# A change to a kernel

A Trainium2 kernel in raw Bass. Each change is traced through the code before it is run; then its result is given, and at the end why.

## The kernel

This version passes the check below. Parts that the changes do not touch are left out, as marked.

~~~python
import concourse.bass as bass
from concourse import mybir
from contextlib import ExitStack
def flamingo_gated_block(nc, x_d, ctx_d, gx_d, gf_d, wg_d, wu_d, wd_d, didx_d, out_d):
    nc.disable_value_cache = True
    f32, f16, bf16, i32 = mybir.dt.float32, mybir.dt.float16, mybir.dt.bfloat16, mybir.dt.int32
    ALU = mybir.AluOpType
    ACT = mybir.ActivationFunctionType
    AX = mybir.AxisListType
    B, S, D = x_d.shape
    SK = ctx_d.shape[1]
    I = wg_d.shape[0]
    P = 128
    H = 16
    HD = D // H
    SCALE = HD ** -0.5
    MASKED = -10000.0
    QT = S // P
    NG, GH = 4, 4
    NEAR = SK - S
    NF = 9
    FL = NEAR // NF
    NT = NF + QT
    KT = [(FL * t, FL) for t in range(NF)] + [(NEAR + P * i, P) for i in range(QT)]
    ST = 3 * HD + 1
    IT = I // P
    DC = D // P
    GC = 4
    CW = I // GC
    FP8_MAX = 448.0
    EXP_BITS = 0x7F800000
    MIN_EXP, ROUND = 2.0 ** -6, 1.5 * 2.0 ** 20
    NEG = -1.0e30
    EPS = 1e-5
    VW = 2 * HD + 1
    LAG = 4
    MAX_AT = 7
    UNITS = GH * NT
    CH = 52
    on_dve = [n % 2 == 1 and (n // UNITS == NG - 1 or not MAX_AT <= n % UNITS < MAX_AT + CH // 2)
              for n in range(NG * UNITS)]
    low_at = [sum(on_dve[m] == on_dve[n] for m in range(n + 1)) for n in range(NG * UNITS)]
    DVE_LOW = sum(on_dve)
    POOL_LOW = NG * UNITS - DVE_LOW
# ... lines 45 to 47 left out
        for qt in range(QT):
# ... lines 49 to 52 left out
    with ExitStack() as ctx:
        def sb(name, shape, dt=f32):
            return ctx.enter_context(nc.sbuf_tensor(name, shape, dt))
        def sem(name):
            return ctx.enter_context(nc.semaphore(name))
        idf = sb("idf", [P, P])
        idh = sb("idh", [P, P], f16)
        idb = sb("idb", [P, P], bf16)
# ... lines 61 to 70 left out
        wgu = sb("wgu", [P, DC, 2 * I], bf16)
        wdn = sb("wdn", [P, IT, D], bf16)
        wsb = sb("wsb", [P, 2 * I])
        wdb = sb("wdb", [P, D])
        xs = sb("xs", [P, QT, D])
        ctxt = sb("ctxt", [P, NT, D])
        vst = sb("vst", [P, NT, H, VW], f16)
        kTh = sb("kTh", [P, NG, SK], f16)
        kTl = sb("kTl", [P, NG, SK], f16)
        qTh = sb("qTh", [P, NG, S], f16)
        qTl = sb("qTl", [P, NG, S], f16)
        kst = [sb(f"kst{i}", [ST, GH, SK], f16) for i in range(2)]
        qst = [sb(f"qst{i}", [ST, GH, S], f16) for i in range(2)]
        suf = sb("suf", [P, QT, D])
        NP, NL = 6, 4
        pr = sb("pr", [P, NP, S])
# ... lines 87 to 90 left out
        mv = sb("mv", [P, QT, 2])
        ve = sb("ve", [P, QT])
        rstd = sb("rstd", [P, QT])
        mch = sb("mch", [P, GH, QT, 4])
# ... lines 95 to 99 left out
        den = sb("den", [P, 3, QT])
        qtT = prl[:, 0:3, :].bitcast(bf16).rearrange("p a b -> p (a b)")[:, 0:IT * P].rearrange("p (c n) -> p c n", c=IT)
        qxT = sb("qxT", [P, DC, P], bf16)
        scs = sb("scs", [P, 2, 8])
        sc = scs[:, 0, :]
        qx = pr[:, 2, :].bitcast(bf16).rearrange("p (n d) -> p n d", n=2)
        flat = ctxt[:, :, :].rearrange("p t d -> p (t d)")
        t_g, t_u, t_v, t_m = (flat[:, i * I:(i + 1) * I] for i in range(4))
        t_q = flat[:, 4 * I:4 * I + I // 2].bitcast(bf16)
        NR = 6
        prf = pr[:, :, :].rearrange("p n s -> p (n s)")
        wring = [pr[:, i, :] for i in range(NR)]
        wdt = [prf[:, i * 3 * D:i * 3 * D + I] for i in range(2)]
        w_v, w_m = (t_v, t_u), (t_m, t_g)
        suff = suf[:, :, :].rearrange("p t d -> p (t d)")
# ... lines 115 to 117 left out
        def weight_job(j):
            if j < 2 * IT:
                rows, n = wring[j % NR], D
            else:
                rows, n = wdt[j % 2], I
            return rows, w_v[j % 2][:, 0:n], w_m[j % 2][:, 0:n], w_q[j % 2][:, 0:n]
        ps = ctx.enter_context(nc.psum_tensor("ps", [P, 8, 512], f32))
        def bank16(n, dt):
            return ps[:, n, :].bitcast(dt)
        consts, gin, idx_in = sem("consts"), sem("gin"), sem("idx_in")
        gate_mm, gate_th = sem("gate_mm"), sem("gate_th")
        wrow_in = [sem(f"wrow_in{i}") for i in range(NR)]
        wscale_ready, w_added, wdn_in = sem("wscale_ready"), sem("w_added"), [sem("wdn_in0"), sem("wdn_in1")]
        wq_ready, wT_mm, wT_sb, wrow_used, diag_ready = (sem(n) for n in ("wq_ready", "wT_mm", "wT_sb", "wrow_used", "diag_ready"))
        dve_s = sem("dve_s")
        x_in, ctx_in = sem("x_in"), sem("ctx_in")
        var_ready, rstd_ready = sem("var_ready"), sem("rstd_ready")
        xl_ready, tp_mm, hi_done, lo_done = sem("xl_ready"), sem("tp_mm"), sem("hi_done"), sem("lo_done")
        vh_done, low_pool, low_dve = sem("vh_done"), sem("low_pool"), sem("low_dve")
        vst_done, suf_mm, suf_done = sem("vst_done"), sem("suf_mm"), sem("suf_done")
        stk = [[sem(f"stk{i}_{r}") for r in range(GH)] for i in range(2)]
        mx_mm, mx_red, m_ready, mT_mm, mrow_ready = (sem(n) for n in ("mx_mm", "mx_red", "m_ready", "mT_mm", "mrow_ready"))
        mrow_in = [sem("mrow_in0"), sem("mrow_in1")]
        w_done, qk_mm, ex_done, pv_done = sem("w_done"), sem("qk_mm"), sem("ex_done"), sem("pv_done")
        o_ev, o_tr, o_done = sem("o_ev"), sem("o_tr"), sem("o_done")
        qx_ready, qxT_mm, qxT_sb = sem("qx_ready"), sem("qxT_mm"), sem("qxT_sb")
        gu_mm, g_sc, th_done, gu_used = sem("gu_mm"), sem("g_sc"), sem("th_done"), sem("gu_used")
        qx_added, qt_added, t_ready, tv_scaled = sem("qx_added"), sem("qt_added"), sem("t_ready"), sem("tv_scaled")
        qt_ready, qtT_mm, qtT_sb, dn_mm = sem("qt_ready"), sem("qtT_mm"), sem("qtT_sb"), sem("dn_mm")
        y_done, out_st = sem("y_done"), sem("out_st")
        NTP = QT + NT
        STK = 6 * 16
        XT = QT * 16
        NJ = 2 * IT + DC
        block = ctx.enter_context(nc.Block())
        def put_shift(sp, b, g):
            sp.wait_ge(mrow_ready, b * NG + g + 1)
            for hh in range(GH):
                sp.dma_start(qst[g % 2][ST - 1:ST, hh, :], mrow[hh:hh + 1, g % 2, :]).then_inc(mrow_in[g % 2], 16)
        def put_stacks(sp, b, g):
            if g >= 2:
                sp.wait_ge(pv_done, b * NG * UNITS + (g - 1) * UNITS)
            for r in range(GH):
                rows = slice(HD * r, HD * r + HD)
                for part, (kp, qp) in enumerate(((kTh, qTh), (kTl, qTh), (kTh, qTl))):
                    to = slice(HD * part, HD * part + HD)
                    sp.dma_start(qst[g % 2][to, r, :], qp[rows, g, :]).then_inc(stk[g % 2][r], 16)
                    sp.dma_start(kst[g % 2][to, r, :], kp[rows, g, :]).then_inc(stk[g % 2][r], 16)
        @block.sync
        def _(sp):
            sp.dma_start(idx[:, :], didx_d.rearrange("(p t) -> p t", t=IT)).then_inc(idx_in, 16)
            sp.dma_start(gates[0:1, 0:1], gx_d.rearrange("(a n) -> a n", a=1)).then_inc(gin, 16)
            sp.dma_start(gates[0:1, 1:2], gf_d.rearrange("(a n) -> a n", a=1)).then_inc(gin, 16)
            for o in range(DC):
                sp.wait_ge(wrow_used, 2 * IT + max(0, o - 1))
                sp.dma_start(wdt[o % 2], wd_d[o * P:(o + 1) * P, :]).then_inc(wdn_in[o % 2], 16)
            sp.wait_ge(wT_sb, NJ)
            with sp.Fori(0, B) as b:
                sp.dma_start(xs[:, :, :], x_d[b].rearrange("(t p) d -> p t d", p=P)).then_inc(x_in, 16)
                sp.dma_start(ctxt[0:FL, 0:NF, :], ctx_d[b, 0:NEAR, :].rearrange("(t p) d -> p t d", p=FL)).then_inc(ctx_in, 16)
                sp.dma_start(ctxt[:, NF:NT, :], ctx_d[b, NEAR:SK, :].rearrange("(t p) d -> p t d", p=P)).then_inc(ctx_in, 16)
                sp.wait_ge(hi_done, b * NTP + NTP)
                sp.wait_ge(lo_done, b * NTP + NTP)
                put_stacks(sp, b, 0)
                put_stacks(sp, b, 1)
                put_shift(sp, b, 0)
                put_shift(sp, b, 1)
                for g in range(2, NG):
                    put_stacks(sp, b, g)
                    put_shift(sp, b, g)
                for qt in range(QT):
                    sp.wait_ge(y_done, b * QT + qt + 1)
                    sp.dma_start(out_d[b, qt * P:(qt + 1) * P, :], xs[:, qt, :]).then_inc(out_st, 16)
                sp.wait_ge(out_st, b * XT + XT)
                sp.nop(nofuse=True)
        def gather_rows(j):
            nc.gpsimd.indirect_dma_start(
                out=wring[j % NR], out_offset=None, in_=(wg_d if j % 2 == 0 else wu_d)[:, :],
                in_offset=bass.IndirectOffsetOnAxis(ap=idx[:, j // 2:j // 2 + 1], axis=0)).then_inc(wrow_in[j % NR], 16)
        @block.gpsimd
        def _(pool):
            nc.gpsimd.memset(idf[:, :], 0.0).then_inc(consts, 1)
            pool.wait_ge(consts, 1)
            nc.gpsimd.memset(onesf[:, :], 1.0).then_inc(consts, 1)
            pool.wait_ge(consts, 2)
            nc.gpsimd.memset(maskT[:, :], 0.0).then_inc(consts, 1)
            pool.wait_ge(consts, 3)
            nc.gpsimd.memset(floor[:, :, :], MASKED / SCALE).then_inc(consts, 1)
            pool.wait_ge(consts, 4)
            nc.gpsimd.memset(cneg[:, :], MASKED).then_inc(consts, 1)
            pool.wait_ge(consts, 5)
            nc.gpsimd.memset(half[:, :], -0.5).then_inc(consts, 1)
            pool.wait_ge(consts, 6)
            nc.gpsimd.memset(vst[:, :, :, 2 * HD:VW], 1.0).then_inc(consts, 1)
            pool.wait_ge(consts, 7)
            nc.gpsimd.memset(kst[0][ST - 1:ST, :, :], 1.0).then_inc(consts, 1)
            pool.wait_ge(consts, 8)
            nc.gpsimd.memset(kst[1][ST - 1:ST, :, :], 1.0).then_inc(consts, 1)
            pool.wait_ge(consts, 9)
            nc.gpsimd.memset(mch[:, :, :, :], -3.0e38).then_inc(consts, 1)
            pool.wait_ge(consts, 10)
            nc.gpsimd.iota(count[:, :], [[-P, QT]], base=S - 1, channel_multiplier=-1,
                           allow_small_or_imprecise_dtypes=True).then_inc(consts, 1)
            pool.wait_ge(consts, 11)
            nc.gpsimd.affine_select(out=idf[:, :], in_=idf[:, :], compare_op=ALU.not_equal, fill=1.0, base=0,
                                    pattern=[[-1, P]], channel_multiplier=1).then_inc(consts, 1)
            pool.wait_ge(consts, 12)
            nc.gpsimd.affine_select(out=maskT[:, :], in_=maskT[:, :], compare_op=ALU.is_ge, fill=NEG, base=0,
                                    pattern=[[1, P]], channel_multiplier=-1).then_inc(consts, 1)
            pool.wait_ge(consts, 13)
            nc.gpsimd.affine_select(out=later[:, :], in_=onesf[:, :], compare_op=ALU.is_gt, fill=0.0, base=0,
                                    pattern=[[-1, P]], channel_multiplier=1).then_inc(consts, 1)
            pool.wait_ge(consts, 14)
            nc.gpsimd.affine_select(out=floor[:, :, :], in_=floor[:, :, :], compare_op=ALU.is_gt, fill=-3.0e38,
                                    base=S - 1, pattern=[[0, GH], [-P, QT]], channel_multiplier=-1).then_inc(consts, 1)
            pool.wait_ge(consts, 15)
            nc.gpsimd.tensor_copy(idh[:, :], idf[:, :]).then_inc(consts, 1)
            pool.wait_ge(consts, 16)
            nc.gpsimd.tensor_copy(idb[:, :], idf[:, :]).then_inc(consts, 1)
            pool.wait_ge(consts, 17)
            pool.wait_ge(idx_in, 16)
            for j in range(NR):
                gather_rows(j)
            for j in range(NJ):
                _, v, m, q = weight_job(j)
                pool.wait_ge(w_added, j + 1)
                if j >= 2:
                    pool.wait_ge(wT_mm, j - 1)
                nc.gpsimd.tensor_tensor(q, v, m, ALU.subtract).then_inc(wq_ready, 1)
                if j + NR < 2 * IT:
                    pool.wait_ge(wrow_used, j + 1)
                    gather_rows(j + NR)
            with pool.Fori(0, B) as b:
                pool.wait_ge(var_ready, 2 * b + 1)
                nc.gpsimd.tensor_tensor(rstd[:, :], ve[:, :], half[:, :], ALU.pow).then_inc(rstd_ready, 1)
                for t, (k0, kn) in enumerate(KT):
                    pool.wait_ge(vh_done, b * NT + t + 1)
                    nc.gpsimd.tensor_tensor(vst[0:kn, t, :, HD:2 * HD],
                                            ctxt[0:kn, t, :].rearrange("p (h d) -> p h d", h=H),
                                            vst[0:kn, t, :, 0:HD], ALU.subtract).then_inc(vst_done, 1)
                for n in range(NG * UNITS):
                    if on_dve[n]:
                        continue
                    t = n % NT
                    q0 = max(0, t - NF) * P
                    kn = KT[t][1]
                    if n >= NL:
                        pool.wait_ge(pv_done, b * NG * UNITS + n - NL + 1)
                    pool.wait_ge(ex_done, b * NG * UNITS + n + 1)
                    nc.gpsimd.tensor_tensor(prl[0:kn, n % NL, q0:S], pr[0:kn, n % NP, q0:S], prh[0:kn, n % NP, q0:S],
                                            ALU.subtract).then_inc(low_pool, 1)
                pool.wait_ge(var_ready, 2 * b + 2)
                nc.gpsimd.tensor_tensor(rstd[:, :], ve[:, :], half[:, :], ALU.pow).then_inc(rstd_ready, 1)
                for qt in range(QT + 1):
                    if qt < QT:
                        pool.wait_ge(qx_added, b * QT + qt + 1)
                        if qt >= 2:
                            pool.wait_ge(qxT_mm, b * QT + qt - 1)
                        nc.gpsimd.tensor_tensor(qx[:, qt % 2, :], pr[:, 1, :], pr[:, 3, :], ALU.subtract).then_inc(qx_ready, 1)
                    if qt >= 1:
                        pool.wait_ge(qt_added, b * QT + qt)
                        if qt >= 2:
                            pool.wait_ge(qtT_mm, b * QT + qt - 1)
                        nc.gpsimd.tensor_tensor(t_q, t_v, t_m, ALU.subtract).then_inc(qt_ready, 1)
        def weight_scale(act, j):
            rows, v, m, q = weight_job(j)
            act.wait_ge(wscale_ready, j + 1)
            if j >= 2:
                act.wait_ge(wq_ready, j - 1)
            nc.scalar.activation(v, rows, ACT.Copy, scale=wsc[:, j % 2, 2:3]).then_inc(wrow_used, 1)
            if j >= 2:
                act.wait_ge(wT_mm, j - 1)
            nc.scalar.activation(diag[j % 2], idf[:, :], ACT.Copy, scale=wsc[:, j % 2, 1:2]).then_inc(diag_ready, 1)
        def weight_keep(act, j):
            act.wait_ge(wT_mm, j + 1)
# ... lines 293 to 297 left out
            else:
# ... lines 299 to 301 left out
                nc.scalar.copy(wdn[:, 8:IT, o * P:(o + 1) * P],
                               bank16(7 - 2 * (j % 2), bf16)[:, 0:(IT - 8) * P].rearrange("p (c n) -> p c n", n=P))
                nc.scalar.copy(wdb[:, o * P:(o + 1) * P], ps[:, j % 2, 0:P]).then_inc(wT_sb, 1)
        def act_shift(act, b, g):
            act.wait_ge(m_ready, b * NG + g + 1)
            nc.scalar.activation(w[:, g % 2, :, :], m16[:, g % 2, :, :], ACT.Exp, bias=cneg[:, 0:1],
                                 scale=SCALE).then_inc(w_done, 1)
            act.wait_ge(mT_mm, b * NG + g + 1)
            if g >= 2:
                act.wait_ge(mrow_in[g % 2], b * 2 * GH * 16 + (g // 2) * GH * 16)
            nc.scalar.copy(mrow[:, g % 2, :], bank16(7, f16)[0:GH, 0:S]).then_inc(mrow_ready, 1)
        def act_out(act, b, h):
            act.wait_ge(pv_done, b * NG * UNITS + (h + 1) * NT)
            if h >= 1:
                act.wait_ge(o_tr, b * H + h)
            nc.scalar.copy(oT[:, :], ps[0:VW, 2 + h % 2, :]).then_inc(o_ev, 1)
        def turn_rows(act, b, qt):
            act.wait_ge(qxT_mm, b * QT + qt + 1)
            if qt >= 1:
                act.wait_ge(gu_mm, b * QT * GC + qt * GC)
            nc.scalar.copy(qxT[:, :, :], bank16(5, bf16)[:, 0:D].rearrange("p (c n) -> p c n", c=DC)).then_inc(qxT_sb, 1)
        def turn_hidden(act, b, qt):
            act.wait_ge(qtT_mm, b * QT + qt + 1)
            if qt >= 1:
                act.wait_ge(dn_mm, b * QT + qt)
            nc.scalar.copy(qtT[:, 0:8, :], bank16(6, bf16).rearrange("p (c n) -> p c n", c=8))
            nc.scalar.copy(qtT[:, 8:IT, :],
                           bank16(7, bf16)[:, 0:(IT - 8) * P].rearrange("p (c n) -> p c n", n=P)).then_inc(qtT_sb, 1)
        @block.scalar
        def _(act):
            act.wait_ge(consts, 17)
            act.wait_ge(gate_mm, 1)
            nc.scalar.activation(tg[:, :], ps[:, 3, 0:2], ACT.Tanh).then_inc(gate_th, 1)
            for j in range(NJ + 1):
                if j < NJ:
                    weight_scale(act, j)
                if j >= 1:
                    weight_keep(act, j - 1)
            with act.Fori(0, B) as b:
                for i in range(NTP):
                    act.wait_ge(tp_mm, b * NTP + i + 1)
                    src = ps[:, 6 + i % 2, :].rearrange("p (g n) -> p g n", g=NG)
                    if i < QT:
                        nc.scalar.copy(qTh[:, :, i * P:(i + 1) * P], src).then_inc(hi_done, 1)
                    else:
                        k0, kn = KT[i - QT]
                        nc.scalar.copy(kTh[:, :, k0:k0 + kn], src[:, :, 0:kn]).then_inc(hi_done, 1)
                for t, (k0, kn) in enumerate(KT):
                    nc.scalar.copy(vst[0:kn, t, :, 0:HD],
                                   ctxt[0:kn, t, :].rearrange("p (h d) -> p h d", h=H)).then_inc(vh_done, 1)
                for qt in range(QT):
                    act.wait_ge(suf_mm, b * QT + qt + 1)
                    nc.scalar.copy(suf[:, qt, :], ps[:, 2 + qt % 2, :]).then_inc(suf_done, 1)
                act_shift(act, b, 0)
                for g in range(NG):
                    for u in range(UNITS):
                        hh, t = divmod(u, NT)
                        q0 = max(0, t - NF) * P
                        kn = KT[t][1]
                        n = g * UNITS + u
                        act.wait_ge(qk_mm, b * NG * UNITS + n + 1)
                        if n >= NP:
                            act.wait_ge(pv_done, b * NG * UNITS + n - NP + 1)
                        nc.scalar.activation(pr[0:kn, n % NP, q0:S], ps[0:kn, n % 2, q0:S], ACT.Exp,
                                             scale=SCALE).then_inc(ex_done, 1)
                        if u == MAX_AT + CH // 2 + 2 and g + 1 < NG:
                            act_shift(act, b, g + 1)
                        if t == LAG and n >= NT:
                            act_out(act, b, g * GH + hh - 1)
                act_out(act, b, H - 1)
                turn_rows(act, b, 0)
                for qt in range(QT):
                    for c in range(GC):
                        n = qt * GC + c
                        act.wait_ge(g_sc, b * QT * GC + n + 1)
                        if qt >= 1 and c == 0:
                            act.wait_ge(qt_ready, b * QT + qt)
                        nc.scalar.activation(t_v[:, c * CW:(c + 1) * CW], t_g[:, c * CW:(c + 1) * CW], ACT.Tanh,
                                             scale=0.5).then_inc(th_done, 1)
                    if qt >= 1:
                        turn_hidden(act, b, qt - 1)
                    if qt + 1 < QT:
                        turn_rows(act, b, qt + 1)
                    act.wait_ge(t_ready, b * QT + qt + 1)
                    nc.scalar.activation(t_v, t_v, ACT.Copy, scale=scs[:, qt % 2, 6:7]).then_inc(tv_scaled, 1)
                turn_hidden(act, b, QT - 1)
        def max_chunk(pe, b, g, j):
            hh, qt, c, k0, k1 = chunks[j]
            n = g * CH + j
            if j % (CH // GH) == 0:
                pe.wait_ge(stk[g % 2][hh], b * 2 * STK + (g // 2 + 1) * STK)
            if n >= 2:
                pe.wait_ge(mx_red, b * NG * CH + n - 1)
            bank = 4 + n % 2
            d0 = NEAR + P * qt
            lo, hi = max(k0, d0), min(k1, d0 + P)
            last = nc.tensor.matmul(ps[:, bank, 0:k1 - k0], qst[g % 2][0:ST - 1, hh, qt * P:(qt + 1) * P],
                                    kst[g % 2][0:ST - 1, hh, k0:k1], start=True, stop=(hi <= lo))
            if hi > lo:
                last = nc.tensor.matmul(ps[:, bank, lo - k0:hi - k0], maskT[:, :], idb[:, lo - d0:hi - d0],
                                        start=False, stop=True)
            last.then_inc(mx_mm, 1)
        def shift_rows(pe, b, g):
            pe.wait_ge(m_ready, b * NG + g + 1)
            for qt in range(QT):
                last = nc.tensor.transpose(bank16(7, f16)[0:GH, qt * P:(qt + 1) * P], m16[:, g % 2, :, qt], idh[:, :])
            last.then_inc(mT_mm, 1)
        def score_unit(pe, b, g, u):
            hh, t = divmod(u, NT)
            k0, kn = KT[t]
            n = g * UNITS + u
            q0 = max(0, t - NF) * P
            if n >= 2:
                pe.wait_ge(ex_done, b * NG * UNITS + n - 1)
            last = nc.tensor.matmul(ps[0:kn, n % 2, q0:S], kst[g % 2][:, hh, k0:k0 + kn], qst[g % 2][:, hh, q0:S],
                                    start=True, stop=(t < NF))
            if t >= NF:
                last = nc.tensor.matmul(ps[:, n % 2, q0:q0 + P], idb[:, :], maskT[:, :], start=False, stop=True)
            last.then_inc(qk_mm, 1)
# ... lines 421 to 436 left out
        def turn_out(pe, b, h):
            pe.wait_ge(o_ev, b * H + h + 1)
            if h >= 1:
                pe.wait_ge(o_done, b * H + h)
            pe.nop(nofuse=True)
            for qt in range(QT):
                last = nc.tensor.transpose(ps[:, 6, qt * VW:(qt + 1) * VW],
                                           oT[:, qt * P:(qt + 1) * P], idf[0:VW, 0:VW])
            last.then_inc(o_tr, 1)
        def ffn_turn(pe, b, qt):
            pe.wait_ge(qx_ready, b * QT + qt + 1)
            if qt >= 1:
                pe.wait_ge(qxT_sb, b * QT + qt)
            for c in range(DC):
                last = nc.tensor.transpose(bank16(5, bf16)[:, c * P:(c + 1) * P], qx[:, qt % 2, c * P:(c + 1) * P],
                                           idb[:, :])
            last.then_inc(qxT_mm, 1)
        def ffn_up(pe, b, qt):
            pe.wait_ge(qxT_sb, b * QT + qt + 1)
            for c in range(GC):
                n = qt * GC + c
                if n >= 2:
                    pe.wait_ge(gu_used, b * QT * GC + n - 1)
                for side in range(2):
                    for k in range(DC):
                        last = nc.tensor.matmul(ps[:, 2 * (n % 2) + side, 0:CW], qxT[:, k, :],
                                                wgu[:, k, side * I + c * CW:side * I + (c + 1) * CW],
                                                start=(k == 0), stop=(k == DC - 1))
                last.then_inc(gu_mm, 1)
        def ffn_down(pe, b, qt):
            pe.wait_ge(qt_ready, b * QT + qt + 1)
            if qt >= 1:
                pe.wait_ge(qtT_sb, b * QT + qt)
            for c in range(IT):
                last = nc.tensor.transpose(bank16(6 + c // 8, bf16)[:, (c % 8) * P:(c % 8 + 1) * P],
                                           t_q[:, c * P:(c + 1) * P], idb[:, :])
            last.then_inc(qtT_mm, 1)
            pe.wait_ge(qtT_sb, b * QT + qt + 1)
            if qt >= 1:
                pe.wait_ge(y_done, b * QT + qt)
            for c in range(IT):
                last = nc.tensor.matmul(ps[:, 4, :], qtT[:, c, :], wdn[:, c, :], start=(c == 0), stop=(c == IT - 1))
            last.then_inc(dn_mm, 1)
        @block.tensor
        def _(pe):
            pe.wait_ge(consts, 17)
            pe.wait_ge(gin, 32)
            nc.tensor.matmul(ps[:, 3, 0:2], onesf[0:1, :], gates[0:1, :], start=True, stop=True).then_inc(gate_mm, 1)
            for j in range(NJ):
                pe.wait_ge(wq_ready, j + 1)
                if j >= 2:
                    pe.wait_ge(wT_sb, j - 1)
                q = weight_job(j)[3]
                quant = (q.rearrange("p (c n) -> p c n", c=DC) if j < 2 * IT else q.rearrange("p (n c) -> p c n", c=IT))
                for c in range(DC if j < 2 * IT else IT):
                    nc.tensor.transpose(bank16(6 - 2 * (j % 2) + c // 8, bf16)[:, (c % 8) * P:(c % 8 + 1) * P],
                                        quant[:, c, :], idb[:, :])
                pe.wait_ge(diag_ready, j + 1)
                nc.tensor.matmul(ps[:, j % 2, 0:P], onesf[:, :], diag[j % 2], start=True, stop=True).then_inc(wT_mm, 1)
            with pe.Fori(0, B) as b:
                for i in range(NTP):
                    if i < QT:
                        pe.wait_ge(xl_ready, b * QT + i + 1)
                        src, kn = pr[:, i % 2, :], P
                    else:
                        if i == QT:
                            pe.wait_ge(ctx_in, b * 32 + 32)
                        kn = KT[i - QT][1]
                        src = ctxt[0:kn, i - QT, :]
                    if i >= 2:
                        pe.wait_ge(lo_done, b * NTP + i - 1)
                    for g in range(NG):
                        last = nc.tensor.transpose(ps[:, 6 + i % 2, g * P:g * P + kn], src[:, g * P:(g + 1) * P],
                                                   idf[0:kn, 0:kn])
                    last.then_inc(tp_mm, 1)
                for qt in range(QT):
                    if qt >= 2:
                        pe.wait_ge(suf_done, b * QT + qt - 1)
                    for i in range(qt, QT):
                        last = nc.tensor.matmul(ps[:, 2 + qt % 2, :], (later if i == qt else onesf)[:, :],
                                                ctxt[:, NF + i, :], start=(i == qt), stop=(i == QT - 1))
                    last.then_inc(suf_mm, 1)
                pe.wait_ge(suf_done, b * QT + QT)
                pe.wait_ge(vst_done, b * NT + NT)
                for j in range(CH):
                    max_chunk(pe, b, 0, j)
                shift_rows(pe, b, 0)
                for g in range(NG):
                    pe.wait_ge(mrow_in[g % 2], b * 2 * GH * 16 + (g // 2 + 1) * GH * 16)
                    for u in range(UNITS + LAG):
                        if u < UNITS:
                            score_unit(pe, b, g, u)
                            if g + 1 < NG and 0 <= u - MAX_AT < CH // 2:
                                max_chunk(pe, b, g + 1, 2 * (u - MAX_AT))
# ... lines 531 to 547 left out
            def __init__(self, dve, base):
                self.dve, self.base, self.n = dve, base, 0
            def step(self, ins):
                ins.then_inc(dve_s, 1)
                self.n += 1
                return ins
            def settle(self):
                self.dve.wait_ge(dve_s, self.base + self.n)
        def add_round(s, v, m):
            s.step(nc.vector.tensor_scalar(m.bitcast(i32), v.bitcast(i32), EXP_BITS, None, ALU.bitwise_and))
            s.settle()
            s.step(nc.vector.tensor_scalar(m, m, MIN_EXP, ROUND, ALU.max, ALU.mult))
            s.settle()
            return nc.vector.tensor_tensor(v, v, m, ALU.add)
        BATCH_STEPS = 2 * 2 * QT + 2 * NG + 8 * H + 16 * QT
# ... lines 563 to 575 left out
        def weight_round(dve, s, j):
            _, v, m, _ = weight_job(j)
            dve.wait_ge(wrow_used, j + 1)
            if j >= 2:
                dve.wait_ge(wq_ready, j - 1)
            add_round(s, v, m).then_inc(w_added, 1)
        def norm_stats(dve, s, b, which):
            for qt in range(QT):
                s.step(nc.vector.bn_stats(stat[:, qt, :], xs[:, qt, :]))
            s.settle()
            dve.nop(nofuse=True)
            for qt in range(QT):
                s.step(nc.vector.bn_aggr(mv[:, qt, :], stat[:, qt, :]))
            s.settle()
            nc.vector.tensor_scalar(ve[:, :], mv[:, :, 1], EPS, None, ALU.add).then_inc(var_ready, 1)
            dve.wait_ge(rstd_ready, 2 * b + which + 1)
        def max_reduce(dve, s, b, g, j):
            hh, qt, c, k0, k1 = chunks[j]
            n = g * CH + j
            dve.wait_ge(mx_mm, b * NG * CH + n + 1)
            nc.vector.tensor_reduce(mch[:, hh, qt, c:c + 1], ps[:, 4 + n % 2, 0:k1 - k0], AX.X, ALU.max).then_inc(mx_red, 1)
        def low_part(dve, b, n):
            t = n % NT
            q0, kn = max(0, t - NF) * P, KT[t][1]
            if n >= NL:
                dve.wait_ge(pv_done, b * NG * UNITS + n - NL + 1)
            dve.wait_ge(ex_done, b * NG * UNITS + n + 1)
            nc.vector.tensor_tensor(prl[0:kn, n % NL, q0:S], pr[0:kn, n % NP, q0:S], prh[0:kn, n % NP, q0:S],
                                    ALU.subtract).then_inc(low_dve, 1)
        def max_finish(dve, s, b, g):
            dve.wait_ge(mx_red, b * NG * CH + (g + 1) * CH)
            if g >= 1:
                dve.wait_ge(m_ready, b * NG + g)
            s.step(nc.vector.tensor_reduce(mg[:, :, :], mch[:, :, :, :], AX.X, ALU.max))
            s.settle()
            s.step(nc.vector.tensor_tensor(mg[:, :, :], mg[:, :, :], floor[:, :, :], ALU.max))
            s.settle()
            nc.vector.tensor_scalar(m16[:, g % 2, :, :], mg[:, :, :], -1.0, None, ALU.mult).then_inc(m_ready, 1)
        def join_out(dve, s, b, h):
            g, hh = divmod(h, GH)
# ... lines 616 to 655 left out
        def ffn_scaled(dve, b, qt):
            sc = scs[:, qt % 2, :]
            for c in range(GC):
                n = qt * GC + c
                cols = slice(c * CW, (c + 1) * CW)
                dve.wait_ge(gu_mm, b * QT * GC + n + 1)
                nc.vector.scalar_tensor_tensor(t_g[:, cols], ps[:, 2 * (n % 2), 0:CW], sc[:, 1:2], wsb[:, cols],
                                               ALU.mult, ALU.mult).then_inc(g_sc, 1)
                nc.vector.scalar_tensor_tensor(t_u[:, cols], ps[:, 2 * (n % 2) + 1, 0:CW], sc[:, 3:4],
                                               wsb[:, I + c * CW:I + (c + 1) * CW], ALU.mult, ALU.mult).then_inc(gu_used, 1)
        def ffn_hidden(dve, s, b, qt):
            sc = scs[:, qt % 2, :]
# ... lines 668 to 679 left out
            s.settle()
            nc.vector.tensor_scalar(sc[:, 7:8], sc[:, 5:6], tg[:, 1:2], None, ALU.mult).then_inc(t_ready, 1)
        def ffn_round(dve, s, b, qt):
            dve.wait_ge(tv_scaled, b * QT + qt + 1)
            if qt >= 1:
                dve.wait_ge(qt_ready, b * QT + qt)
            add_round(s, t_v, t_m).then_inc(qt_added, 1)
        def ffn_out(dve, s, b, qt):
            sc, y = scs[:, qt % 2, :], pr[:, 4, :]
            if qt >= 1:
                dve.wait_ge(y_done, b * QT + qt)
            dve.wait_ge(dn_mm, b * QT + qt + 1)
            s.step(nc.vector.scalar_tensor_tensor(y, ps[:, 4, :], sc[:, 7:8], wdb[:, :], ALU.mult, ALU.mult))
            s.settle()
            nc.vector.tensor_tensor(xs[:, qt, :], xs[:, qt, :], y, ALU.add).then_inc(y_done, 1)
        @block.vector
        def _(dve):
            dve.wait_ge(consts, 17)
            s = Steps(dve, 0)
            for j in range(NJ + 1):
                if j < NJ:
                    weight_stats(dve, s, j)
                if j >= 1:
                    weight_round(dve, s, j - 1)
            setup = s.n
            with dve.Fori(0, B) as b:
                s = Steps(dve, b * BATCH_STEPS + setup)
                dve.wait_ge(x_in, b * 16 + 16)
                norm_stats(dve, s, b, 0)
                for qt in range(QT):
                    if qt >= 2:
                        dve.wait_ge(tp_mm, b * NTP + qt - 1)
                    nc.vector.tensor_scalar(pr[:, qt % 2, :], xs[:, qt, :], mv[:, qt, 0:1], rstd[:, qt:qt + 1],
                                            ALU.subtract, ALU.mult).then_inc(xl_ready, 1)
                for i in range(NTP):
                    dve.wait_ge(hi_done, b * NTP + i + 1)
                    src = ps[:, 6 + i % 2, :].rearrange("p (g n) -> p g n", g=NG)
                    if i < QT:
                        hi, lo, kn = qTh[:, :, i * P:(i + 1) * P], qTl[:, :, i * P:(i + 1) * P], P
                    else:
                        k0, kn = KT[i - QT]
                        hi, lo = kTh[:, :, k0:k0 + kn], kTl[:, :, k0:k0 + kn]
                    nc.vector.tensor_tensor(lo, src[:, :, 0:kn], hi, ALU.subtract).then_inc(lo_done, 1)
                for j in range(CH):
                    max_reduce(dve, s, b, 0, j)
                max_finish(dve, s, b, 0)
                dve.wait_ge(suf_done, b * QT + QT)
                dve.wait_ge(gate_th, 1)
                for g in range(NG):
                    for u in range(UNITS + 1):
                        if g + 1 < NG and 0 <= u - MAX_AT < CH // 2:
                            max_reduce(dve, s, b, g + 1, 2 * (u - MAX_AT))
                            max_reduce(dve, s, b, g + 1, 2 * (u - MAX_AT) + 1)
                        if g + 1 < NG and u == MAX_AT + CH // 2:
                            max_finish(dve, s, b, g + 1)
                        if u >= 1 and on_dve[g * UNITS + u - 1]:
                            low_part(dve, b, g * UNITS + u - 1)
                        if u < UNITS and u % NT == LAG + 4 and g * GH + u // NT >= 1:
                            join_out(dve, s, b, g * GH + u // NT - 1)
                join_out(dve, s, b, H - 1)
                s.settle()
                norm_stats(dve, s, b, 1)
                ffn_rows(dve, s, b, 0)
                for qt in range(QT):
                    ffn_scaled(dve, b, qt)
                    if qt + 1 < QT:
                        ffn_rows(dve, s, b, qt + 1)
                    ffn_hidden(dve, s, b, qt)
                    if qt >= 1:
                        ffn_out(dve, s, b, qt - 1)
                    ffn_round(dve, s, b, qt)
                ffn_out(dve, s, b, QT - 1)
                assert s.n == BATCH_STEPS, s.n
_INS = ['x', 'ctx_2048', 'g_xattn', 'g_ffn', 'L0_ffn_w_gate', 'L0_ffn_w_up', 'L0_ffn_w_down', 'L0_ffn_down_reorder_index']
def kernel(**inputs):
# ... lines 755 to 760 left out
    for name in _INS:
        a = np.ascontiguousarray(inputs[name])
        arrays[f"in_{name}"] = a
        args.append(nc.dram_tensor(f"in_{name}", a.shape, mb.dt.from_np(a.dtype), kind="ExternalInput").ap())
    out = nc.dram_tensor("out_0", inputs['x'].shape, mb.dt.float32, kind="ExternalOutput").ap()
# ... lines 766 to 769 left out
~~~

## The check

Each version is built for the chip and then run in the instruction-level simulator with its race detector on. The run must end, and the outputs must be finite and agree with the reference within bounds. A version can fail by a data race, a semaphore race, a deadlock, NaN or inf, wrong values, a read of memory that it has not written, or a refusal by the build. The simulator fills memory that was never written with NaN and refuses most reads of bytes that still belong to an earlier tile.

## Change 1, to the kernel above

~~~diff
--- before.py
+++ after.py
@@ -35,6 +35,7 @@
     VW = 2 * HD + 1
     LAG = 4
     MAX_AT = 7
+    XL_AT = 8
     UNITS = GH * NT
     CH = 52
     on_dve = [n % 2 == 1 and (n // UNITS == NG - 1 or not MAX_AT <= n % UNITS < MAX_AT + CH // 2)
@@ -74,7 +75,8 @@
         wdb = sb("wdb", [P, D])
         xs = sb("xs", [P, QT, D])
         ctxt = sb("ctxt", [P, NT, D])
-        vst = sb("vst", [P, NT, H, VW], f16)
+        vsf = sb("vsf", [P, NT * H * VW // 2])
+        vst = vsf[:, :].bitcast(f16).rearrange("p (t h d) -> p t h d", t=NT, h=H)
         kTh = sb("kTh", [P, NG, SK], f16)
         kTl = sb("kTl", [P, NG, SK], f16)
         qTh = sb("qTh", [P, NG, S], f16)
@@ -103,9 +105,8 @@
         scs = sb("scs", [P, 2, 8])
         sc = scs[:, 0, :]
         qx = pr[:, 2, :].bitcast(bf16).rearrange("p (n d) -> p n d", n=2)
-        flat = ctxt[:, :, :].rearrange("p t d -> p (t d)")
-        t_g, t_u, t_v, t_m = (flat[:, i * I:(i + 1) * I] for i in range(4))
-        t_q = flat[:, 4 * I:4 * I + I // 2].bitcast(bf16)
+        t_g, t_u, t_v, t_m = (vsf[:, i * I:(i + 1) * I] for i in range(4))
+        t_q = vsf[:, 4 * I:4 * I + I // 2].bitcast(bf16)
         NR = 6
         prf = pr[:, :, :].rearrange("p n s -> p (n s)")
         wring = [pr[:, i, :] for i in range(NR)]
@@ -130,7 +131,7 @@
         wscale_ready, w_added, wdn_in = sem("wscale_ready"), sem("w_added"), [sem("wdn_in0"), sem("wdn_in1")]
         wq_ready, wT_mm, wT_sb, wrow_used, diag_ready = (sem(n) for n in ("wq_ready", "wT_mm", "wT_sb", "wrow_used", "diag_ready"))
         dve_s = sem("dve_s")
-        x_in, ctx_in = sem("x_in"), sem("ctx_in")
+        x_in, ctx_in, ones_in = [sem(f"x_in{t}") for t in range(QT)], sem("ctx_in"), sem("ones_in")
         var_ready, rstd_ready = sem("var_ready"), sem("rstd_ready")
         xl_ready, tp_mm, hi_done, lo_done = sem("xl_ready"), sem("tp_mm"), sem("hi_done"), sem("lo_done")
         vh_done, low_pool, low_dve = sem("vh_done"), sem("low_pool"), sem("low_dve")
@@ -144,25 +145,57 @@
         gu_mm, g_sc, th_done, gu_used = sem("gu_mm"), sem("g_sc"), sem("th_done"), sem("gu_used")
         qx_added, qt_added, t_ready, tv_scaled = sem("qx_added"), sem("qt_added"), sem("t_ready"), sem("tv_scaled")
         qt_ready, qtT_mm, qtT_sb, dn_mm = sem("qt_ready"), sem("qtT_mm"), sem("qtT_sb"), sem("dn_mm")
-        y_done, out_st = sem("y_done"), sem("out_st")
+        y_done, out_st = sem("y_done"), [sem(f"out_st{t}") for t in range(QT)]
         NTP = QT + NT
         STK = 6 * 16
-        XT = QT * 16
+        TB = (6, 7, 0, 1)
         NJ = 2 * IT + DC
         block = ctx.enter_context(nc.Block())
         def put_shift(sp, b, g):
             sp.wait_ge(mrow_ready, b * NG + g + 1)
             for hh in range(GH):
                 sp.dma_start(qst[g % 2][ST - 1:ST, hh, :], mrow[hh:hh + 1, g % 2, :]).then_inc(mrow_in[g % 2], 16)
-        def put_stacks(sp, b, g):
-            if g >= 2:
+        def put_stacks(sp, g, to, hi, lo, order):
+            for r in range(GH):
+                for part in range(3):
+                    sp.dma_start(to[g % 2][HD * part:HD * part + HD, r, :],
+                                 (hi, lo)[order[part]][HD * r:HD * r + HD, g, :]).then_inc(stk[g % 2][r], 16)
+        def put_keys(sp, g):
+            put_stacks(sp, g, kst, kTh, kTl, (0, 1, 0))
+        def put_queries(sp, g):
+            put_stacks(sp, g, qst, qTh, qTl, (0, 0, 1))
+        def load_x(sp, b, qt):
+            sp.dma_start(xs[:, qt, :], x_d[b, qt * P:(qt + 1) * P, :]).then_inc(x_in[qt], 16)
+        def load_context(sp, b):
+            sp.dma_start(ctxt[0:FL, 0:NF, :], ctx_d[b, 0:NEAR, :].rearrange("(t p) d -> p t d", p=FL)).then_inc(ctx_in, 16)
+            sp.dma_start(ctxt[:, NF:NT, :], ctx_d[b, NEAR:SK, :].rearrange("(t p) d -> p t d", p=P)).then_inc(ctx_in, 16)
+        def moves(sp, b, more):
+            sp.wait_ge(hi_done, b * NTP + NT)
+            sp.wait_ge(lo_done, b * NTP + NT)
+            put_keys(sp, 0)
+            sp.wait_ge(hi_done, b * NTP + NTP)
+            sp.wait_ge(lo_done, b * NTP + NTP)
+            put_queries(sp, 0)
+            put_keys(sp, 1)
+            put_queries(sp, 1)
+            put_shift(sp, b, 0)
+            if more:
+                sp.wait_ge(vst_done, b * NT + NT)
+                sp.wait_ge(suf_done, b * QT + QT)
+                load_context(sp, b + 1)
+            put_shift(sp, b, 1)
+            for g in range(2, NG):
                 sp.wait_ge(pv_done, b * NG * UNITS + (g - 1) * UNITS)
-            for r in range(GH):
-                rows = slice(HD * r, HD * r + HD)
-                for part, (kp, qp) in enumerate(((kTh, qTh), (kTl, qTh), (kTh, qTl))):
-                    to = slice(HD * part, HD * part + HD)
-                    sp.dma_start(qst[g % 2][to, r, :], qp[rows, g, :]).then_inc(stk[g % 2][r], 16)
-                    sp.dma_start(kst[g % 2][to, r, :], kp[rows, g, :]).then_inc(stk[g % 2][r], 16)
+                put_keys(sp, g)
+                put_queries(sp, g)
+                put_shift(sp, b, g)
+            for qt in range(QT + 1):
+                if qt < QT:
+                    sp.wait_ge(y_done, b * QT + qt + 1)
+                    sp.dma_start(out_d[b, qt * P:(qt + 1) * P, :], xs[:, qt, :]).then_inc(out_st[qt], 16)
+                if qt >= 1 and more:
+                    sp.wait_ge(out_st[qt - 1], b * 16 + 16)
+                    load_x(sp, b + 1, qt - 1)
         @block.sync
         def _(sp):
             sp.dma_start(idx[:, :], didx_d.rearrange("(p t) -> p t", t=IT)).then_inc(idx_in, 16)
@@ -171,25 +204,15 @@
             for o in range(DC):
                 sp.wait_ge(wrow_used, 2 * IT + max(0, o - 1))
                 sp.dma_start(wdt[o % 2], wd_d[o * P:(o + 1) * P, :]).then_inc(wdn_in[o % 2], 16)
-            sp.wait_ge(wT_sb, NJ)
-            with sp.Fori(0, B) as b:
-                sp.dma_start(xs[:, :, :], x_d[b].rearrange("(t p) d -> p t d", p=P)).then_inc(x_in, 16)
-                sp.dma_start(ctxt[0:FL, 0:NF, :], ctx_d[b, 0:NEAR, :].rearrange("(t p) d -> p t d", p=FL)).then_inc(ctx_in, 16)
-                sp.dma_start(ctxt[:, NF:NT, :], ctx_d[b, NEAR:SK, :].rearrange("(t p) d -> p t d", p=P)).then_inc(ctx_in, 16)
-                sp.wait_ge(hi_done, b * NTP + NTP)
-                sp.wait_ge(lo_done, b * NTP + NTP)
-                put_stacks(sp, b, 0)
-                put_stacks(sp, b, 1)
-                put_shift(sp, b, 0)
-                put_shift(sp, b, 1)
-                for g in range(2, NG):
-                    put_stacks(sp, b, g)
-                    put_shift(sp, b, g)
-                for qt in range(QT):
-                    sp.wait_ge(y_done, b * QT + qt + 1)
-                    sp.dma_start(out_d[b, qt * P:(qt + 1) * P, :], xs[:, qt, :]).then_inc(out_st, 16)
-                sp.wait_ge(out_st, b * XT + XT)
-                sp.nop(nofuse=True)
+                if o == 1:
+                    load_context(sp, 0)
+                    for qt in range(QT):
+                        load_x(sp, 0, qt)
+            with sp.Fori(0, B - 1) as b:
+                moves(sp, b, True)
+            moves(sp, B - 1, False)
+            for qt in range(QT):
+                sp.wait_ge(out_st[qt], 16 * B)
         def gather_rows(j):
             nc.gpsimd.indirect_dma_start(
                 out=wring[j % NR], out_offset=None, in_=(wg_d if j % 2 == 0 else wu_d)[:, :],
@@ -208,33 +231,31 @@
             pool.wait_ge(consts, 5)
             nc.gpsimd.memset(half[:, :], -0.5).then_inc(consts, 1)
             pool.wait_ge(consts, 6)
-            nc.gpsimd.memset(vst[:, :, :, 2 * HD:VW], 1.0).then_inc(consts, 1)
+            nc.gpsimd.memset(kst[0][ST - 1:ST, :, :], 1.0).then_inc(consts, 1)
             pool.wait_ge(consts, 7)
-            nc.gpsimd.memset(kst[0][ST - 1:ST, :, :], 1.0).then_inc(consts, 1)
+            nc.gpsimd.memset(kst[1][ST - 1:ST, :, :], 1.0).then_inc(consts, 1)
             pool.wait_ge(consts, 8)
-            nc.gpsimd.memset(kst[1][ST - 1:ST, :, :], 1.0).then_inc(consts, 1)
+            nc.gpsimd.memset(mch[:, :, :, :], -3.0e38).then_inc(consts, 1)
             pool.wait_ge(consts, 9)
-            nc.gpsimd.memset(mch[:, :, :, :], -3.0e38).then_inc(consts, 1)
-            pool.wait_ge(consts, 10)
             nc.gpsimd.iota(count[:, :], [[-P, QT]], base=S - 1, channel_multiplier=-1,
                            allow_small_or_imprecise_dtypes=True).then_inc(consts, 1)
-            pool.wait_ge(consts, 11)
+            pool.wait_ge(consts, 10)
             nc.gpsimd.affine_select(out=idf[:, :], in_=idf[:, :], compare_op=ALU.not_equal, fill=1.0, base=0,
                                     pattern=[[-1, P]], channel_multiplier=1).then_inc(consts, 1)
-            pool.wait_ge(consts, 12)
+            pool.wait_ge(consts, 11)
             nc.gpsimd.affine_select(out=maskT[:, :], in_=maskT[:, :], compare_op=ALU.is_ge, fill=NEG, base=0,
                                     pattern=[[1, P]], channel_multiplier=-1).then_inc(consts, 1)
-            pool.wait_ge(consts, 13)
+            pool.wait_ge(consts, 12)
             nc.gpsimd.affine_select(out=later[:, :], in_=onesf[:, :], compare_op=ALU.is_gt, fill=0.0, base=0,
                                     pattern=[[-1, P]], channel_multiplier=1).then_inc(consts, 1)
-            pool.wait_ge(consts, 14)
+            pool.wait_ge(consts, 13)
             nc.gpsimd.affine_select(out=floor[:, :, :], in_=floor[:, :, :], compare_op=ALU.is_gt, fill=-3.0e38,
                                     base=S - 1, pattern=[[0, GH], [-P, QT]], channel_multiplier=-1).then_inc(consts, 1)
+            pool.wait_ge(consts, 14)
+            nc.gpsimd.tensor_copy(idh[:, :], idf[:, :]).then_inc(consts, 1)
             pool.wait_ge(consts, 15)
-            nc.gpsimd.tensor_copy(idh[:, :], idf[:, :]).then_inc(consts, 1)
+            nc.gpsimd.tensor_copy(idb[:, :], idf[:, :]).then_inc(consts, 1)
             pool.wait_ge(consts, 16)
-            nc.gpsimd.tensor_copy(idb[:, :], idf[:, :]).then_inc(consts, 1)
-            pool.wait_ge(consts, 17)
             pool.wait_ge(idx_in, 16)
             for j in range(NR):
                 gather_rows(j)
@@ -255,6 +276,7 @@
                     nc.gpsimd.tensor_tensor(vst[0:kn, t, :, HD:2 * HD],
                                             ctxt[0:kn, t, :].rearrange("p (h d) -> p h d", h=H),
                                             vst[0:kn, t, :, 0:HD], ALU.subtract).then_inc(vst_done, 1)
+                nc.gpsimd.memset(vst[:, :, :, 2 * HD:VW], 1.0).then_inc(ones_in, 1)
                 for n in range(NG * UNITS):
                     if on_dve[n]:
                         continue
@@ -329,7 +351,7 @@
                            bank16(7, bf16)[:, 0:(IT - 8) * P].rearrange("p (c n) -> p c n", n=P)).then_inc(qtT_sb, 1)
         @block.scalar
         def _(act):
-            act.wait_ge(consts, 17)
+            act.wait_ge(consts, 16)
             act.wait_ge(gate_mm, 1)
             nc.scalar.activation(tg[:, :], ps[:, 3, 0:2], ACT.Tanh).then_inc(gate_th, 1)
             for j in range(NJ + 1):
@@ -340,11 +362,11 @@
             with act.Fori(0, B) as b:
                 for i in range(NTP):
                     act.wait_ge(tp_mm, b * NTP + i + 1)
-                    src = ps[:, 6 + i % 2, :].rearrange("p (g n) -> p g n", g=NG)
-                    if i < QT:
-                        nc.scalar.copy(qTh[:, :, i * P:(i + 1) * P], src).then_inc(hi_done, 1)
+                    src = ps[:, TB[i % 4], :].rearrange("p (g n) -> p g n", g=NG)
+                    if i >= NT:
+                        nc.scalar.copy(qTh[:, :, (i - NT) * P:(i - NT + 1) * P], src).then_inc(hi_done, 1)
                     else:
-                        k0, kn = KT[i - QT]
+                        k0, kn = KT[i]
                         nc.scalar.copy(kTh[:, :, k0:k0 + kn], src[:, :, 0:kn]).then_inc(hi_done, 1)
                 for t, (k0, kn) in enumerate(KT):
                     nc.scalar.copy(vst[0:kn, t, :, 0:HD],
@@ -479,7 +501,7 @@
             last.then_inc(dn_mm, 1)
         @block.tensor
         def _(pe):
-            pe.wait_ge(consts, 17)
+            pe.wait_ge(consts, 16)
             pe.wait_ge(gin, 32)
             nc.tensor.matmul(ps[:, 3, 0:2], onesf[0:1, :], gates[0:1, :], start=True, stop=True).then_inc(gate_mm, 1)
             for j in range(NJ):
@@ -493,20 +515,21 @@
                                         quant[:, c, :], idb[:, :])
                 pe.wait_ge(diag_ready, j + 1)
                 nc.tensor.matmul(ps[:, j % 2, 0:P], onesf[:, :], diag[j % 2], start=True, stop=True).then_inc(wT_mm, 1)
+            pe.wait_ge(wT_sb, NJ)
             with pe.Fori(0, B) as b:
                 for i in range(NTP):
-                    if i < QT:
-                        pe.wait_ge(xl_ready, b * QT + i + 1)
-                        src, kn = pr[:, i % 2, :], P
+                    if i < NT:
+                        if i == 0:
+                            pe.wait_ge(ctx_in, b * 32 + 32)
+                        kn = KT[i][1]
+                        src = ctxt[0:kn, i, :]
                     else:
-                        if i == QT:
-                            pe.wait_ge(ctx_in, b * 32 + 32)
-                        kn = KT[i - QT][1]
-                        src = ctxt[0:kn, i - QT, :]
-                    if i >= 2:
-                        pe.wait_ge(lo_done, b * NTP + i - 1)
+                        pe.wait_ge(xl_ready, b * QT + i - NT + 1)
+                        src, kn = pr[:, i - NT, :], P
+                    if i >= 4:
+                        pe.wait_ge(lo_done, b * NTP + i - 3)
                     for g in range(NG):
-                        last = nc.tensor.transpose(ps[:, 6 + i % 2, g * P:g * P + kn], src[:, g * P:(g + 1) * P],
+                        last = nc.tensor.transpose(ps[:, TB[i % 4], g * P:g * P + kn], src[:, g * P:(g + 1) * P],
                                                    idf[0:kn, 0:kn])
                     last.then_inc(tp_mm, 1)
                 for qt in range(QT):
@@ -517,10 +540,11 @@
                                                 ctxt[:, NF + i, :], start=(i == qt), stop=(i == QT - 1))
                     last.then_inc(suf_mm, 1)
                 pe.wait_ge(suf_done, b * QT + QT)
-                pe.wait_ge(vst_done, b * NT + NT)
                 for j in range(CH):
                     max_chunk(pe, b, 0, j)
                 shift_rows(pe, b, 0)
+                pe.wait_ge(vst_done, b * NT + NT)
+                pe.wait_ge(ones_in, b + 1)
                 for g in range(NG):
                     pe.wait_ge(mrow_in[g % 2], b * 2 * GH * 16 + (g // 2 + 1) * GH * 16)
                     for u in range(UNITS + LAG):
@@ -581,6 +605,8 @@
             add_round(s, v, m).then_inc(w_added, 1)
         def norm_stats(dve, s, b, which):
             for qt in range(QT):
+                if which == 0:
+                    dve.wait_ge(x_in[qt], b * 16 + 16)
                 s.step(nc.vector.bn_stats(stat[:, qt, :], xs[:, qt, :]))
             s.settle()
             dve.nop(nofuse=True)
@@ -694,7 +720,7 @@
             nc.vector.tensor_tensor(xs[:, qt, :], xs[:, qt, :], y, ALU.add).then_inc(y_done, 1)
         @block.vector
         def _(dve):
-            dve.wait_ge(consts, 17)
+            dve.wait_ge(consts, 16)
             s = Steps(dve, 0)
             for j in range(NJ + 1):
                 if j < NJ:
@@ -704,20 +730,19 @@
             setup = s.n
             with dve.Fori(0, B) as b:
                 s = Steps(dve, b * BATCH_STEPS + setup)
-                dve.wait_ge(x_in, b * 16 + 16)
-                norm_stats(dve, s, b, 0)
-                for qt in range(QT):
-                    if qt >= 2:
-                        dve.wait_ge(tp_mm, b * NTP + qt - 1)
-                    nc.vector.tensor_scalar(pr[:, qt % 2, :], xs[:, qt, :], mv[:, qt, 0:1], rstd[:, qt:qt + 1],
-                                            ALU.subtract, ALU.mult).then_inc(xl_ready, 1)
                 for i in range(NTP):
+                    if i == XL_AT:
+                        norm_stats(dve, s, b, 0)
+                        for qt in range(QT):
+                            nc.vector.tensor_scalar(pr[:, qt, :], xs[:, qt, :], mv[:, qt, 0:1], rstd[:, qt:qt + 1],
+                                                    ALU.subtract, ALU.mult).then_inc(xl_ready, 1)
                     dve.wait_ge(hi_done, b * NTP + i + 1)
-                    src = ps[:, 6 + i % 2, :].rearrange("p (g n) -> p g n", g=NG)
-                    if i < QT:
-                        hi, lo, kn = qTh[:, :, i * P:(i + 1) * P], qTl[:, :, i * P:(i + 1) * P], P
+                    src = ps[:, TB[i % 4], :].rearrange("p (g n) -> p g n", g=NG)
+                    if i >= NT:
+                        cols, kn = slice((i - NT) * P, (i - NT + 1) * P), P
+                        hi, lo = qTh[:, :, cols], qTl[:, :, cols]
                     else:
-                        k0, kn = KT[i - QT]
+                        k0, kn = KT[i]
                         hi, lo = kTh[:, :, k0:k0 + kn], kTl[:, :, k0:k0 + kn]
                     nc.vector.tensor_tensor(lo, src[:, :, 0:kn], hi, ALU.subtract).then_inc(lo_done, 1)
                 for j in range(CH):
~~~

### Trace

1. The hunks in order.
 - `XL_AT = 8` is new.
 - `vst` becomes an f16 view of the new fp32 `vsf`. `t_g, t_u, t_v, t_m, t_q` move from `ctxt` into `vsf`.
 - `x_in` and `out_st` become lists of QT; `ones_in` is new.
 - `TB = (6, 7, 0, 1)` names the transpose banks.
 - `put_stacks` splits into `put_keys` and `put_queries`. `load_x`, `load_context` and `moves` are new; SP runs `Fori(0, B - 1)` plus an unrolled last batch.
 - `consts` drops from 17 to 16; the ones memset moves into the Pool batch loop.
 - ACT, PE and DVE turn contexts first and queries last, four banks deep.
 - PE waits `wT_sb` before its loop, and `vst_done` and `ones_in` after `shift_rows`.
 - DVE waits per-tile `x_in`; `norm_stats` and the normalised rows move to i == 8, into four `pr` slots.

2. Shapes. `suf[:, qt, :]` takes a 512-column bank, so D = 512, HD = 32, VW = 65. `pr[:, qt, :]` holds a D row in S columns, so S = 512, QT = 4, NT = 13, NTP = 17. `vsf` has 13*16*65/2 = 6760 fp32, the same 27040 bytes as before. The old `flat` had 6656 and already held 4.5*I, so the scratch fits. Each f16 index maps to the same byte as before. No growth.

3. Constants. Counting increments: idf 1, onesf 2, maskT 3, floor 4, cneg 5, half 6, kst 7 and 8, mch 9, iota 10, selects 11 to 14, idh 15, idb 16. The waits match, and the three consumers wait for 16.

4. Do the early loads hit setup scratch? At o == 1 SP loads `ctxt` and `xs` while weight jobs run. Printed scratch is `w_v` and `w_m` in `vsf` and rows in `pr`. The lines defining `w_q` and `diag` are left out, just after `suff` is named; parts of weight_stats and weight_keep are left out too. Nothing printed in setup touches `ctxt` or `xs`. The dropped SP wait has its substitute in `pe.wait_ge(wT_sb, NJ)`, needed because jobs use banks 0, 1 and 4 to 7.

5. Can batch 0 overwrite live `vsf` or `pr`? ACT's `vst` copies follow `tp_mm`, hence PE's `wT_sb` wait, hence every `wq_ready`. DVE writes `pr` at i == 8, after eight `hi_done`, so after the same wait. Both close.

6. Can batch b+1 overwrite `vsf` while batch b's FFN uses it? ACT waits `qtT_mm` in `turn_hidden(QT-1)`. That implies the last `qt_ready`, so `qt_added`, `tv_scaled` and `t_ready` are complete, and PE has read `t_q`. Pool's `vst` subtract and ones memset come after `vh_done`. In the other direction, the first `t_g` write waits `gu_mm`, which PE raises after all value matmuls; the Trainium skill states matmuls start and complete in program order. Ordered both ways.

7. Transpose banks. i = 4 reuses bank 6 and waits `lo_done` i-3 = 1; i = 16 also uses bank 6 and waits 13, the reader of i = 12. The DVE read waits `hi_done`, so ACT has left that bank. The skill says two engines on one bank and quadrant collide, so the neighbours matter. Banks 0 and 1 last held gate/up n = 14. `ffn_up` at n = 15 waits only 14 `gu_used`, leaving n = 14 open; but `ffn_down(3)` waits `qt_ready`, which follows all of `ffn_scaled(3)` on DVE. Banks 6 and 7 are protected by `qtT_sb`.

8. Leaving the transposes: score n = 0 writes bank 0 with no `ex_done` wait, while i = 14 left data there. PE first waits `m_ready` in `shift_rows`; DVE raises it after all 17 `lo` subtracts and the max reductions. The same wait covers i = 13 in bank 7. `max_chunk` in bank 4 follows `stk`, which follows `lo_done` of this batch, so DVE has finished the previous `ffn_out`.

9. Stacks. Keys use order (0,1,0): kTh, kTl, kTh. Queries use (0,0,1): qTh, qTh, qTl. Both match the old table. Each r gets 3 + 3 DMAs of 16 = 96 = STK. The first 13 `hi_done` are now the contexts, so `put_keys(0)` at `b*NTP + NT` reads complete kTh and kTl; queries wait 17. Old `kst` readers on PE precede this batch's transposes. For g = 3 the wait is 2*UNITS, covering group 1, which shares slot 1.

10. Context prefetch. `load_context(b+1)` follows `vst_done` and `suf_done` of batch b. Readers of `ctxt` are PE transposes and suffix matmuls, ACT copies and Pool subtracts; all precede those counts. PE passed its `ctx_in` wait of b*32+32 earlier, so the new increments cannot satisfy the old wait.

11. `xs` prefetch. Store qt follows `y_done`; `load_x(b+1, qt-1)` waits `out_st[qt-1]` at b*16+16, fed by one DMA a batch. DVE's reads of that tile precede its `y_done`. Trip qt = 4 reloads tile 3. The final waits reach 16*B. The largest index is B-1. B is not printed; B of at least 2 is the natural case for the loop.

12. `pr` in later batches: slot 2 held `qx`, read by PE before `qxT_mm`; slots 1 and 3 were read by Pool before `qx_ready`. DVE at i == 8 has seen transposes PE issued after those. ACT's next exponentials wait `qk_mm`, after the query transposes. ffn_rows is partly unseen, but its later stages print this chain.

13. Is there a cycle? At i == 8 DVE needs `x_in` and `rstd_ready`. Pool is at `var_ready` and needs nothing from the current transposes. PE can run four ahead, then resumes on `lo_done`; it needs `xl_ready` only at i = 13. SP's `vst_done` wait comes after `put_shift(0)`, and to enter its score loop at g = 0 PE needs only that shift, Pool's values and ones. Pool issues its memset before any wait on `pv_done`. No cycle.

14. The ones column: formerly written once, it is now destroyed by each FFN and rewritten each batch. `pe.wait_ge(ones_in, b + 1)` stands before any value matmul. `BATCH_STEPS` keeps its count, since no stepped instruction was added. SP's dropped nop followed a trailing wait; the new loop body ends in a DMA.

15. Forecast: no fault found. The riskiest access is the new batch's write into `vst` over FFN scratch, closed by the `qtT_mm` wait in `turn_hidden` and by the ones rewrite with `ones_in`. Left-out scratch definitions remain the main doubt. A pass is expected.

Verdict before the run: it passes the check (chance of passing: 85 in 100).

### Result

The version passed the check.

## Why change 1 passed

A near version failed with a data race:

~~~text
PsumBankConflict: PSUM bank conflict (core 0): PE WRITE(ps) and the earlier Activation READ(ps) both use PSUM bank 6, partitions 0-31, and nothing orders them: the earlier instruction is Activation instruction #104 and engine PE is only synchronized with Activation instructions through #103.
Prior Instruction I-3209 : ACT TensorCopy wait:S[wT_mm]>=25 out=[dt.bfloat16@wdn_set+256:[[5632, 128], [512, 8], [1, 128]]] in=[dt.bfloat16@ps_set+6144:[[8192, 128], [1, 1024]]] 
[cut]
~~~

From that version to this one:

~~~diff
--- before.py
+++ after.py
@@ -516,4 +516,5 @@
                 pe.wait_ge(diag_ready, j + 1)
                 nc.tensor.matmul(ps[:, j % 2, 0:P], onesf[:, :], diag[j % 2], start=True, stop=True).then_inc(wT_mm, 1)
+            pe.wait_ge(wT_sb, NJ)
             with pe.Fori(0, B) as b:
                 for i in range(NTP):
~~~

The easiest place to break was the hand-over of PSUM from weight setup to the batch loop. `pe.wait_ge(wT_sb, NJ)` before PE's `Fori` keeps it right.

In the message, `wdn` rows are 5632 elements, so IT = 11 with D = 512, and NJ = 2*11 + 4 = 26. The ACT read waits `wT_mm` 25, so it belongs to job 24; its offset 256 is o = 2. Job 24 uses bank 6. The last `wT_sb` wait of PE's setup loop, at j = 25, is for 24, which covers jobs 0 to 23 only. The `diag_ready` wait after it does not help, because ACT issues job 25's diag before job 24's `weight_keep`. Without the added line the first context transpose, into `TB[0]` = 6, has nothing ordering it after that read. The message names bank 6 and both engines; that the PE write is this first transpose is likely, since its id is cut.

The old kernel was protected through SP: `sp.wait_ge(wT_sb, NJ)` preceded the loads, and PE's transposes waited for `xl_ready` or `ctx_in`. Moving the loads to `if o == 1:` ended that, because `ctx_in` no longer implies finished setup.

The rule comes from the message and from the Trainium skill's PSUM page: two engines on one bank and quadrant must be ordered.

On a chip. No chip run of this version is shown, and a pass in the simulator leaves that open.

The trace in hindsight. The forecast was right. Step 4 decided it: it noticed the dropped SP wait, named `pe.wait_ge(wT_sb, NJ)` as its substitute and listed banks 0, 1 and 4 to 7. Step 15 ranked the `vst` rewrite over FFN scratch as riskiest, while the near run failed at the step 4 line; no run shown tests removing the `vst` guards. Step 4's unseen `w_q` and `diag`, step 12's partly unseen `ffn_rows` and step 11's assumption about B rested on unprinted lines; the pass settles these for the simulator only.

To carry over. When a load is hoisted ahead of a setup phase, check whether its completion semaphore was also carrying that phase's end to another engine, and recount whether the setup loop's own waits cover its last two jobs before their PSUM banks are reused.
